# A change to a kernel

A Trainium2 kernel in Tile. Each change is traced through the code before it is run; then its result is given, and at the end why.

## The inputs

The reference program's inputs, by name, type and shape:

~~~text
x: float32 [8, 256, 32, 32]
L0_conv_g1: float32 [256]
L0_conv_b1: float32 [256]
L0_conv_wq: float32 [256, 256]
L0_conv_bq: float32 [256]
L0_conv_wk: float32 [256, 256]
L0_conv_bk: float32 [256]
L0_conv_wv: float32 [1024, 256]
L0_conv_bv: float32 [1024]
L0_conv_wp: float32 [256, 1024]
L0_conv_bp: float32 [256]
L0_conv_g2: float32 [256]
L0_conv_b2: float32 [256]
L0_conv_w1: float32 [1024, 256]
L0_conv_bb1: float32 [1024]
L0_conv_w2: float32 [256, 1024]
L0_conv_bb2: float32 [256]
L1_conv_w1: float32 [64, 256]
L1_conv_bn1_g: float32 [64]
L1_conv_bn1_b: float32 [64]
L1_conv_bn1_m: float32 [64]
L1_conv_bn1_v: float32 [64]
L1_conv_woff: float32 [27, 64, 3, 3]
L1_conv_boff: float32 [27]
L1_conv_w2: float32 [64, 64, 3, 3]
L1_conv_dcn_b: float32 [64]
L1_conv_bn2_g: float32 [64]
L1_conv_bn2_b: float32 [64]
L1_conv_bn2_m: float32 [64]
L1_conv_bn2_v: float32 [64]
L1_conv_w3: float32 [256, 64]
L1_conv_bn3_g: float32 [256]
L1_conv_bn3_b: float32 [256]
L1_conv_bn3_m: float32 [256]
L1_conv_bn3_v: float32 [256]
L2_conv_weights: float32 [256, 256, 3, 3]
L2_conv_gamma: float32 [256]
L2_conv_beta: float32 [256]
L3_conv_w_cv1: float32 [128, 256, 3, 3]
L3_conv_bn1_g: float32 [128]
L3_conv_bn1_b: float32 [128]
L3_conv_bn1_m: float32 [128]
L3_conv_bn1_v: float32 [128]
L3_conv_w_dw: float32 [128, 1, 3, 3]
L3_conv_b_dw: float32 [128]
L3_conv_ln_g: float32 [128]
L3_conv_ln_b: float32 [128]
L3_conv_w_inp: float32 [128, 128]
L3_conv_b_inp: float32 [128]
L3_conv_w_off: float32 [128, 72]
L3_conv_b_off: float32 [72]
L3_conv_w_msk: float32 [128, 36]
L3_conv_b_msk: float32 [36]
L3_conv_w_out: float32 [128, 256]
L3_conv_b_out: float32 [256]
L3_conv_bn2_g: float32 [256]
L3_conv_bn2_b: float32 [256]
L3_conv_bn2_m: float32 [256]
L3_conv_bn2_v: float32 [256]
~~~

## The kernel

This version passes the check below.

~~~python
from contextlib import ExitStack
import concourse.bass as bass
import concourse.tile as tile
from concourse import mybir
from concourse.masks import make_identity
from concourse._compat import with_exitstack
F32 = mybir.dt.float32
BF16 = mybir.dt.bfloat16
I32 = mybir.dt.int32
I16 = mybir.dt.int16
AF = mybir.ActivationFunctionType
ALU = mybir.AluOpType
AX = mybir.AxisListType
PSUM = bass.MemoryType.PSUM
DRAM = bass.MemoryType.DRAM
P = 128
C = 256
H = W = 32
N = H * W
HALF = N // 2
NT = N // P
EPS = 1e-5
NH, KD, HD = 16, 16, 64
DH, HID = NH * HD, 1024
PW = W + 1
PF = 1152
NCH = PF // P
TR = PW * PW
CORNERS = [(0, 0), (0, 1), (1, 0), (1, 1)]
CB = 64
K2 = 9
G3, GC = 4, 32
GK = G3 * K2
_COLS = [
    ("g1", 2), ("b1", 2), ("bq", 4), ("bk", 4), ("bp", 2), ("g2", 2), ("b2", 2), ("bb1", 8), ("bb2", 2),
    ("bn_g", 7), ("bn_b", 7), ("bn_m", 7), ("bn_v", 7),
    ("boff", 1), ("dcn_b", 1), ("gamma", 2), ("beta", 2),
    ("b_dw", 1), ("ln_g", 1), ("ln_b", 1), ("w_dw", 9), ("b_out", 2),
]
COL, NCOL = {}, 0
for _name, _n in _COLS:
    COL[_name] = NCOL
    NCOL += _n
BN_L1A, BN_L1B, BN_L1C, BN_L3A, BN_L3B = 0, 1, 2, 4, 5
def interior(flat, rows=H, row0=0):
    o = (row0 + 1) * PW
    return flat[:, o : o + rows * PW].rearrange("c (r w) -> c r w", w=PW)[:, :, 1 : W + 1]
def tap(flat, t, rows, row0):
    o = (row0 + t // 3) * PW + t % 3
    return flat[:, o : o + rows * PW].rearrange("c (r w) -> c r w", w=PW)[:, :, 0:W]
def pixels(ap):
    return ap.rearrange("c (r w) -> c r w", w=W)
@with_exitstack
def conv_seq_kernel(ctx: ExitStack, tc: tile.TileContext, d: dict, out: bass.AP):
    nc = tc.nc
    x_in = d["x"]
    B = x_in.shape[0]
    const = ctx.enter_context(tc.tile_pool(name="const", bufs=1))
    dram = ctx.enter_context(tc.tile_pool(name="dram", bufs=1, space=DRAM))
    x = const.tile([P, 2, B, N], F32, name="x")
    for b in range(B):
        nc.sync.dma_start(x[:, :, b, :], x_in[b].rearrange("(t p) h w -> p t (h w)", p=P))
    ident = const.tile([P, P], F32, name="ident")
    make_identity(nc, ident)
    eps = const.tile([P, 1], F32, name="eps")
    nc.vector.memset(eps, EPS)
    vec = const.tile([P, NCOL], F32, name="vec")
    nc.scalar.dma_start(vec, d["vec"])
    def col(name, i=0, n=1, p=P):
        o = COL[name] + i
        return vec[:p, o : o + n]
    bn_s = const.tile([P, 7], F32, name="bn_s")
    bn_t = const.tile([P, 7], F32, name="bn_t")
    nc.scalar.activation(bn_s, col("bn_v", 0, 7), AF.Sqrt, bias=eps)
    nc.vector.reciprocal(bn_s, bn_s)
    nc.vector.tensor_mul(bn_s, bn_s, col("bn_g", 0, 7))
    nc.vector.tensor_mul(bn_t, bn_s, col("bn_m", 0, 7))
    nc.vector.tensor_sub(bn_t, col("bn_b", 0, 7), bn_t)
    shift_dcn = const.tile([P, 1], F32, name="shift_dcn")
    nc.vector.tensor_mul(shift_dcn, bn_s[:, BN_L1B : BN_L1B + 1], col("dcn_b"))
    nc.vector.tensor_add(shift_dcn, shift_dcn, bn_t[:, BN_L1B : BN_L1B + 1])
    shift_out = const.tile([P, 2], F32, name="shift_out")
    nc.vector.tensor_mul(shift_out, bn_s[:, BN_L3B : BN_L3B + 2], col("b_out", 0, 2))
    nc.vector.tensor_add(shift_out, shift_out, bn_t[:, BN_L3B : BN_L3B + 2])
    stats = const.tile([P, 3, 2, B * 2, 6], F32, name="stats")
    mv = const.tile([P, 3, 2, 2], F32, name="mv")
    def batch_norm(i, gamma, beta, pre=None):
        for t in range(2):
            nc.vector.bn_aggr(mv[:, i, t, :], stats[:, i, t, :, :].rearrange("p n s -> p (n s)"))
        mean, var = mv[:, i, :, 0], mv[:, i, :, 1]
        s = const.tile([P, 2], F32, name=f"norm_s{i}")
        t_ = const.tile([P, 2], F32, name=f"norm_t{i}")
        if pre is not None:
            nc.vector.tensor_mul(var, var, pre)
            nc.vector.tensor_mul(var, var, pre)
            nc.vector.tensor_mul(mean, mean, pre)
        nc.scalar.activation(s, var, AF.Sqrt, bias=eps)
        nc.vector.reciprocal(s, s)
        nc.vector.tensor_mul(s, s, gamma)
        nc.vector.tensor_mul(t_, mean, s)
        nc.vector.tensor_sub(t_, beta, t_)
        if pre is not None:
            nc.vector.tensor_mul(s, s, pre)
        return s, t_
    with ExitStack() as s0:
        w = s0.enter_context(tc.tile_pool(name="a_w", bufs=1))
        wq = w.tile([P, 2, 512], F32, name="wq")
        nc.sync.dma_start(wq, d["wqT"].rearrange("(t p) o -> p t o", p=P))
        wk = w.tile([P, 2, 512], F32, name="wk")
        nc.sync.dma_start(wk, d["wkT"].rearrange("(t p) o -> p t o", p=P))
        wv = w.tile([P, 2, DH], F32, name="wv")
        nc.sync.dma_start(wv, d["wvT"].rearrange("(t p) o -> p t o", p=P))
        wp = w.tile([P, 8, C], F32, name="wp")
        nc.sync.dma_start(wp, d["wpT"].rearrange("(t p) o -> p t o", p=P))
        bv = w.tile([P, DH], F32, name="bv")
        nc.sync.dma_start(bv, d["bv"].partition_broadcast(P))
        bq4 = w.tile([P, 4], F32, name="bq4")
        nc.vector.tensor_scalar_mul(bq4, col("bq", 0, 4), 4.0)
        yp = s0.enter_context(tc.tile_pool(name="a_y", bufs=1))
        qp = s0.enter_context(tc.tile_pool(name="a_q", bufs=2))
        vp = s0.enter_context(tc.tile_pool(name="a_v", bufs=10))
        op = s0.enter_context(tc.tile_pool(name="a_o", bufs=4))
        ep = s0.enter_context(tc.tile_pool(name="a_e", bufs=3))
        ap = s0.enter_context(tc.tile_pool(name="a_t", bufs=2))
        sp = s0.enter_context(tc.tile_pool(name="a_s", bufs=4))
        ps_s = s0.enter_context(tc.tile_pool(name="ps_s", bufs=2, space=PSUM))
        ps_t = s0.enter_context(tc.tile_pool(name="ps_t", bufs=2, space=PSUM))
        ps_v = s0.enter_context(tc.tile_pool(name="ps_v", bufs=2, space=PSUM))
        for b in range(B):
            for t in range(2):
                for h in range(2):
                    nc.vector.bn_stats(stats[:, 0, t, 2 * b + h, :], x[:, t, b, h * HALF : (h + 1) * HALF])
        s1, t1 = batch_norm(0, col("g1", 0, 2), col("b1", 0, 2))
        def project(b):
            y = yp.tile([P, 2, N], F32, name="y")
            for t in range(2):
                nc.vector.tensor_scalar(y[:, t, :], x[:, t, b, :], s1[:, t : t + 1], t1[:, t : t + 1], ALU.mult, ALU.add)
            return y
        def values(y, half):
            vs = []
            for mt in range(NT):
                ps = ps_s.tile([P, N], F32, name="sc")[:, :512]
                for t in range(2):
                    nc.tensor.matmul(
                        ps, y[:, t, mt * P : (mt + 1) * P], wv[:, t, half * 512 : (half + 1) * 512],
                        start=t == 0, stop=t == 1,
                    )
                v = vp.tile([P, 512], F32, name="v")
                nc.vector.tensor_add(v, ps, bv[:, half * 512 : (half + 1) * 512])
                vs.append(v)
            return vs
        def queries_keys(y, g):
            q = qp.tile([P, N], F32, name="q")
            k = qp.tile([P, N], F32, name="k")
            for dst, wt, scale, bias in ((q, wq, 4.0, bq4[:, g : g + 1]), (k, wk, 1.0, col("bk", g))):
                ps = ps_s.tile([P, N], F32, name="sc")
                for h in range(2):
                    for t in range(2):
                        nc.tensor.matmul(
                            ps[:, h * HALF : (h + 1) * HALF], wt[:, t, g * P : (g + 1) * P], y[:, t, h * HALF : (h + 1) * HALF],
                            start=t == 0, stop=t == 1,
                        )
                nc.scalar.activation(dst, ps, AF.Identity, bias=bias, scale=scale)
            return q, k
        def softmax(q, k, j, nt):
            r = slice(32 * j, 32 * j + KD)
            ps = ps_s.tile([P, N], F32, name="sc")
            for h in range(2):
                nc.tensor.matmul(
                    ps[:, h * HALF : (h + 1) * HALF], q[r, nt * P : (nt + 1) * P], k[r, h * HALF : (h + 1) * HALF],
                    start=True, stop=True,
                )
            nmax = sp.tile([P, 1], F32, name="nmax")
            nc.vector.tensor_reduce(nmax, ps, AX.X, ALU.max, negate=True)
            e = ep.tile([P, N], F32, name="e")
            total = sp.tile([P, 1], F32, name="total")
            nc.scalar.activation(e, ps, AF.Exp, bias=nmax, accum_out=total)
            nc.vector.reciprocal(total, total)
            nc.vector.tensor_scalar_mul(e, e, total)
            return e
        def attend(q, k, vs, g):
            os_ = []
            for pair in range(2):
                o = op.tile([P, N], F32, name="o")
                for h in range(2):
                    av = ps_v.tile([P, 512], F32, name="av")
                    for e in range(2):
                        j = 2 * pair + e
                        vc = slice(((4 * g + j) % 8) * HD, ((4 * g + j) % 8 + 1) * HD)
                        at = ap.tile([P, NT, HALF], F32, name="at")
                        for tt in range(4):
                            sm = softmax(q, k, j, 4 * h + tt)
                            for i in range(2):
                                ps = ps_t.tile([P, 512], F32, name="tr")
                                for mt in range(4):
                                    m0 = (4 * i + mt) * P
                                    nc.tensor.transpose(ps[:, mt * P : (mt + 1) * P], sm[:, m0 : m0 + P], ident)
                                dst = at[:, 4 * i : 4 * i + 4, tt * P : (tt + 1) * P]
                                src = ps.rearrange("p (m n) -> p m n", n=P)
                                if i == 0:
                                    nc.scalar.copy(dst, src)
                                else:
                                    nc.vector.tensor_copy(dst, src)
                        for mt in range(NT):
                            nc.tensor.matmul(
                                av[e * HD : (e + 1) * HD, :], vs[mt][:, vc], at[:, mt, :], start=mt == 0, stop=mt == NT - 1,
                            )
                    nc.vector.tensor_copy(o[:, h * HALF : (h + 1) * HALF], av)
                os_.append(o)
            return os_
        def add_projected(b, g, os_):
            for t in range(2):
                for h in range(2):
                    ps = ps_s.tile([P, N], F32, name="sc")[:, :512]
                    for i in range(2):
                        nc.tensor.matmul(
                            ps, wp[:, 2 * g + i, t * P : (t + 1) * P], os_[i][:, h * HALF : (h + 1) * HALF], start=i == 0, stop=i == 1,
                        )
                    xs = x[:, t, b, h * HALF : (h + 1) * HALF]
                    if g == 0:
                        nc.vector.scalar_tensor_tensor(xs, ps, col("bp", t), xs, ALU.add, ALU.add)
                    else:
                        nc.vector.tensor_add(xs, ps, xs)
                    if g == 3:
                        nc.vector.bn_stats(stats[:, 1, t, 2 * b + h, :], xs)
        for b in range(B):
            y = project(b)
            for g in range(4):
                if g % 2 == 0:
                    vs = values(y, g // 2)
                q, k = queries_keys(y, g)
                add_projected(b, g, attend(q, k, vs, g))
    with ExitStack() as s1_:
        w = s1_.enter_context(tc.tile_pool(name="b_w", bufs=1))
        w1 = w.tile([P, 2, HID], F32, name="w1")
        nc.sync.dma_start(w1, d["w1T"].rearrange("(t p) o -> p t o", p=P))
        w2 = w.tile([P, 8, C], F32, name="w2")
        nc.sync.dma_start(w2, d["w2T"].rearrange("(t p) o -> p t o", p=P))
        c1 = w.tile([P, 2, CB], F32, name="c1")
        nc.sync.dma_start(c1, d["l1_w1T"].rearrange("(t p) o -> p t o", p=P))
        c3 = w.tile([CB, C], F32, name="c3")
        nc.sync.dma_start(c3, d["l1_w3T"])
        woff = w.tile([CB, 9, 27], F32, name="woff")
        nc.sync.dma_start(woff, d["l1_woff"])
        wd = w.tile([P, 5, CB], F32, name="wd")
        nc.sync.dma_start(wd[:, 0:4, :], d["l1_w2"][0:512].rearrange("(t p) o -> p t o", p=P))
        nc.sync.dma_start(wd[0:CB, 4, :], d["l1_w2"][512:576])
        grid = w.tile([P, NT, K2, 2], F32, name="grid1")
        nc.sync.dma_start(grid, d["grid1"])
        h1s = [w.tile([CB, PF], F32, name=f"h1_{i}") for i in range(2)]
        for t in h1s:
            nc.gpsimd.memset(t, 0.0)
        sb = s1_.enter_context(tc.tile_pool(name="b_sb", bufs=2))
        hp = s1_.enter_context(tc.tile_pool(name="b_h", bufs=10))
        one = s1_.enter_context(tc.tile_pool(name="b_one", bufs=1))
        gp = s1_.enter_context(tc.tile_pool(name="b_g", bufs=3))
        pp = s1_.enter_context(tc.tile_pool(name="b_ps", bufs=8, space=PSUM))
        def bank():
            return pp.tile([P, 512], F32, name="ps")
        s2, t2 = batch_norm(1, col("g2", 0, 2), col("b2", 0, 2))
        def mlp(b):
            for h in range(2):
                cols = slice(h * HALF, (h + 1) * HALF)
                y = sb.tile([P, 2, HALF], F32, name="y2")
                for t in range(2):
                    nc.vector.tensor_scalar(y[:, t, :], x[:, t, b, cols], s2[:, t : t + 1], t2[:, t : t + 1], ALU.mult, ALU.add)
                hid = []
                for ht in range(8):
                    ps = bank()
                    for t in range(2):
                        nc.tensor.matmul(ps, w1[:, t, ht * P : (ht + 1) * P], y[:, t, :], start=t == 0, stop=t == 1)
                    hh = hp.tile([P, HALF], F32, name="hid")
                    nc.scalar.activation(hh, ps, AF.Relu, bias=col("bb1", ht))
                    nc.vector.tensor_scalar_min(hh, hh, 6.0)
                    hid.append(hh)
                for t in range(2):
                    ps = bank()
                    for ht in range(8):
                        nc.tensor.matmul(ps, w2[:, ht, t * P : (t + 1) * P], hid[ht], start=ht == 0, stop=ht == 7)
                    xs = x[:, t, b, cols]
                    nc.vector.scalar_tensor_tensor(xs, ps, col("bb2", t), xs, ALU.add, ALU.add)
        def corners(pool, wpool, pos, mask, npts, order):
            shape = [P, NT, npts, 2]
            nc.vector.tensor_scalar(pos, pos, -1.0, float(H), ALU.max, ALU.min)
            near = pool.tile(shape, I32, name="near")
            nc.vector.tensor_copy(near, pos)
            low = pool.tile(shape, F32, name="low")
            nc.vector.tensor_copy(low, near)
            over = pool.tile(shape, F32, name="over")
            nc.vector.tensor_tensor(over, low, pos, ALU.is_gt)
            nc.vector.tensor_sub(low, low, over)
            nc.vector.tensor_scalar_min(low, low, float(H - 1))
            hi = over
            nc.vector.tensor_sub(hi, pos, low)
            lo = pos
            nc.vector.tensor_scalar(lo, hi, -1.0, 1.0, ALU.mult, ALU.add)
            iy, ix = order
            cell = pool.tile([P, NT, npts], F32, name="cell")
            nc.vector.scalar_tensor_tensor(cell, low[:, :, :, iy], float(PW), low[:, :, :, ix], ALU.mult, ALU.add)
            wts = wpool.tile([P, NT, npts, 4], F32, name="wts")
            wm = pool.tile([P, NT, npts], F32, name="wm")
            for dy, wy in ((0, lo), (1, hi)):
                nc.vector.tensor_mul(wm, wy[:, :, :, iy], mask)
                for dx, wx in ((0, lo), (1, hi)):
                    nc.vector.tensor_mul(wts[:, :, :, 2 * dy + dx], wm, wx[:, :, :, ix])
            return cell, wts
        def l1_front(b):
            h1 = h1s[b % 2]
            for h in range(2):
                ps = bank()
                for t in range(2):
                    nc.tensor.matmul(ps[:CB, :], c1[:, t, :], x[:, t, b, h * HALF : (h + 1) * HALF], start=t == 0, stop=t == 1)
                nc.scalar.activation(
                    interior(h1, H // 2, h * H // 2), pixels(ps[:CB, :]), AF.Relu,
                    bias=bn_t[:CB, BN_L1A : BN_L1A + 1], scale=bn_s[:CB, BN_L1A : BN_L1A + 1],
                )
            v = sb.tile([P, NCH, CB], F32, name="v1")
            for c0, c1_ in ((0, 8), (8, NCH)):
                ps = bank()
                for ch in range(c0, c1_):
                    nc.tensor.transpose(ps[:, (ch - c0) * CB : (ch - c0 + 1) * CB], h1[:, ch * P : (ch + 1) * P], ident[:CB, :CB])
                nc.vector.tensor_copy(v[:, c0:c1_, :].rearrange("p a c -> p (a c)"), ps[:, : (c1_ - c0) * CB])
            table = dram.tile([TR, 4 * CB], F32, name=f"table1_{b}")
            for i, (dy, dx) in enumerate(CORNERS):
                shift = dy * PW + dx
                write_table(table[:, i * CB : (i + 1) * CB], v, shift)
            offc = one.tile([27, N], F32, name="offc")
            for h in range(2):
                ps = bank()
                for k in range(9):
                    nc.tensor.matmul(
                        ps[:27, :], woff[:, k, :], tap(h1, k, H // 2, h * H // 2), start=k == 0, stop=k == 8,
                    )
                nc.scalar.activation(offc[:, h * HALF : (h + 1) * HALF], ps[:27, :], AF.Identity, bias=col("boff", p=27))
            ps = bank()
            for t in range(NT):
                nc.tensor.transpose(ps[:, t * 27 : (t + 1) * 27], offc[:, t * P : (t + 1) * P], ident[:27, :27])
            off = ps[:, : NT * 27].rearrange("p (t o) -> p t o", o=27)
            mask = one.tile([P, NT, K2], F32, name="mask")
            nc.scalar.activation(mask, off[:, :, 18:27], AF.Sigmoid)
            pos = one.tile([P, NT, K2, 2], F32, name="pos")
            nc.vector.tensor_add(pos, off[:, :, 0:18].rearrange("p t (k i) -> p t k i", i=2), grid)
            cell, wts = corners(one, sb, pos, mask, K2, (0, 1))
            idx = sb.tile([P, NT, K2], I32, name="idx")
            nc.vector.tensor_scalar_add(idx, cell, float(PW + 1))
            return table, idx, wts
        def write_table(dst, v, shift):
            nc.sync.dma_start(dst[0 : P - shift], v[shift:P, 0, :])
            body = dst[P - shift : (NCH - 1) * P - shift]
            nc.sync.dma_start(body.rearrange("(t p) c -> p t c", p=P), v[:, 1 : NCH - 1, :])
            tail = (NCH - 1) * P - shift
            nc.sync.dma_start(dst[tail:TR], v[0 : TR - tail, NCH - 1, :])
        def l1_back(b, table, idx, wts):
            for h in range(2):
                st = one.tile([P, 5, HALF], F32, name="st")
                for tt in range(4):
                    t = 4 * h + tt
                    g = gp.tile([P, K2, 4 * CB], F32, name="g")
                    for k in range(K2):
                        nc.gpsimd.indirect_dma_start(
                            out=g[:, k, :], out_offset=None, in_=table,
                            in_offset=bass.IndirectOffsetOnAxis(ap=idx[:, t, k : k + 1], axis=0),
                        )
                    gv = g.rearrange("p k (q c) -> p (k q) c", c=CB)
                    wt = wts[:, t].rearrange("p k q -> p (k q)").unsqueeze(2).to_broadcast([P, K2 * 4, CB])
                    nc.vector.tensor_mul(gv, gv, wt)
                    s = sb.tile([P, K2, CB], F32, name="samp")
                    nc.vector.tensor_reduce(s, g.rearrange("p k (q c) -> p k c q", c=CB), AX.X, ALU.add)
                    sf = s.rearrange("p k c -> p (k c)")
                    ps = bank()
                    for i in range(4):
                        nc.tensor.transpose(ps[:, i * P : (i + 1) * P], sf[:, i * P : (i + 1) * P], ident)
                    ps2 = bank()
                    nc.tensor.transpose(ps2[:CB, :P], sf[:, 512:576], ident)
                    nc.scalar.copy(st[:, 0:4, tt * P : (tt + 1) * P], ps.rearrange("p (i n) -> p i n", n=P))
                    nc.scalar.copy(st[:CB, 4, tt * P : (tt + 1) * P], ps2[:CB, :P])
                ps = bank()
                for i in range(5):
                    r = P if i < 4 else CB
                    nc.tensor.matmul(ps[:CB, :], wd[:r, i, :], st[:r, i, :], start=i == 0, stop=i == 4)
                h2 = sb.tile([CB, HALF], F32, name="h2")
                nc.scalar.activation(h2, ps[:CB, :], AF.Relu, bias=shift_dcn[:CB], scale=bn_s[:CB, BN_L1B : BN_L1B + 1])
                for t in range(2):
                    ps = bank()
                    nc.tensor.matmul(ps, c3[:, t * P : (t + 1) * P], h2, start=True, stop=True)
                    xs = x[:, t, b, h * HALF : (h + 1) * HALF]
                    i = BN_L1C + t
                    nc.vector.scalar_tensor_tensor(xs, ps, bn_s[:, i : i + 1], xs, ALU.mult, ALU.add)
                    nc.vector.tensor_scalar(xs, xs, bn_t[:, i : i + 1], 0.0, ALU.add, ALU.max)
        ahead = None
        for b in range(B):
            mlp(b)
            front = l1_front(b)
            if ahead is not None:
                l1_back(b - 1, *ahead)
            ahead = front
        l1_back(B - 1, *ahead)
    with ExitStack() as s2_:
        w = s2_.enter_context(tc.tile_pool(name="c_w", bufs=1))
        sb = s2_.enter_context(tc.tile_pool(name="c_sb", bufs=2))
        pp = s2_.enter_context(tc.tile_pool(name="c_ps", bufs=6, space=PSUM))
        ones = w.tile([P, 1], F32, name="ones")
        nc.vector.memset(ones, 1.0)
        ws = w.tile([P, 2, 9, C], BF16, name="ws")
        acc = w.tile([P, 2, B, N], I16, name="acc")
        scaling = w.tile([P, 2], F32, name="scaling")
        ps_a = [pp.tile([P, 1], F32, name="psa", bufs=2) for _ in range(2)]
        for t in range(2):
            wf = sb.tile([P, 9, C], F32, name="wf")
            nc.sync.dma_start(wf, d["l2_w"][t * P : (t + 1) * P])
            nc.scalar.activation(ws[:, t], wf, AF.Sign)
            nc.scalar.activation(wf, wf, AF.Abs)
            for o in range(2):
                for k in range(9):
                    nc.tensor.matmul(
                        ps_a[o], wf[:, k, o * P : (o + 1) * P], ones, start=t == 0 and k == 0, stop=t == 1 and k == 8,
                    )
        for o in range(2):
            nc.vector.tensor_scalar_mul(scaling[:, o : o + 1], ps_a[o], 1.0 / (9 * C))
        xbs = [w.tile([P, 2, PF], BF16, name=f"xb{i}") for i in range(2)]
        for t in xbs:
            nc.gpsimd.memset(t, 0.0)
        for b in range(B):
            xb = xbs[b % 2]
            for t in range(2):
                nc.scalar.activation(interior(xb[:, t, :]), pixels(x[:, t, b, :]), AF.Sign)
            for o in range(2):
                for h in range(2):
                    ps = pp.tile([P, 512], F32, name="ps")
                    n = 0
                    for t in range(2):
                        for k in range(9):
                            nc.tensor.matmul(
                                ps, ws[:, t, k, o * P : (o + 1) * P], tap(xb[:, t, :], k, H // 2, h * H // 2),
                                start=n == 0, stop=n == 17,
                            )
                            n += 1
                    nc.vector.bn_stats(stats[:, 2, o, 2 * b + h, :], ps)
                    nc.scalar.copy(acc[:, o, b, h * HALF : (h + 1) * HALF], ps)
        s3, t3 = batch_norm(2, col("gamma", 0, 2), col("beta", 0, 2), pre=scaling)
        for b in range(B):
            for t in range(2):
                xs = x[:, t, b, :]
                nc.vector.scalar_tensor_tensor(xs, acc[:, t, b, :], s3[:, t : t + 1], xs, ALU.mult, ALU.add)
                nc.vector.tensor_scalar_add(xs, xs, t3[:, t : t + 1])
    with ExitStack() as s3_:
        w = s3_.enter_context(tc.tile_pool(name="d_w", bufs=1))
        wc = w.tile([P, 2, 9, P], F32, name="wc")
        nc.sync.dma_start(wc, d["l3_wcv1"].rearrange("(t p) k o -> p t k o", p=P))
        winp = w.tile([P, P], F32, name="winp")
        nc.sync.dma_start(winp, d["l3_winp"])
        wom = w.tile([P, 3 * GK], F32, name="wom")
        nc.sync.dma_start(wom, d["l3_wom"])
        wout = w.tile([P, C], F32, name="wout")
        nc.sync.dma_start(wout, d["l3_wout"])
        binp = w.tile([1, P], F32, name="binp")
        nc.sync.dma_start(binp, d["l3_binp"].unsqueeze(0))
        inside = w.tile([1, PF], F32, name="inside")
        nc.sync.dma_start(inside, d["inside"].unsqueeze(0))
        bom = w.tile([P, 3 * GK], F32, name="bom")
        nc.sync.dma_start(bom, d["l3_bom"].partition_broadcast(P))
        grid = w.tile([P, NT, GK, 2], F32, name="grid3")
        nc.sync.dma_start(grid, d["grid3"])
        first = w.tile([P, GK], F32, name="first")
        nc.sync.dma_start(first, d["first"].partition_broadcast(P))
        mean_w = w.tile([P, P], F32, name="mean_w")
        nc.vector.memset(mean_w, 1.0 / P)
        xpad = w.tile([P, 2, PF], F32, name="xpad")
        nc.gpsimd.memset(xpad, 0.0)
        h3s = [w.tile([P, PF], F32, name=f"h3_{i}") for i in range(2)]
        for t in h3s:
            nc.gpsimd.memset(t, 0.0)
        sb = s3_.enter_context(tc.tile_pool(name="d_sb", bufs=2))
        one = s3_.enter_context(tc.tile_pool(name="d_one", bufs=1))
        gp = s3_.enter_context(tc.tile_pool(name="d_g", bufs=6))
        pp = s3_.enter_context(tc.tile_pool(name="d_ps", bufs=8, space=PSUM))
        def bank3():
            return pp.tile([P, 512], F32, name="ps")
        def l3_front(b):
            for t in range(2):
                nc.scalar.copy(interior(xpad[:, t, :]), pixels(x[:, t, b, :]))
            h3 = h3s[b % 2]
            for h in range(2):
                ps = bank3()
                n = 0
                for t in range(2):
                    for k in range(9):
                        nc.tensor.matmul(
                            ps, wc[:, t, k, :], tap(xpad[:, t, :], k, H // 2, h * H // 2), start=n == 0, stop=n == 17,
                        )
                        n += 1
                nc.scalar.activation(
                    interior(h3, H // 2, h * H // 2), pixels(ps), AF.Silu,
                    bias=bn_t[:, BN_L3A : BN_L3A + 1], scale=bn_s[:, BN_L3A : BN_L3A + 1],
                )
            v = sb.tile([P, NCH, P], F32, name="v3")
            for c0 in range(0, NCH, 4):
                c1_ = min(c0 + 4, NCH)
                ps = bank3()
                for ch in range(c0, c1_):
                    dst = ps[:, (ch - c0) * P : (ch - c0 + 1) * P]
                    nc.tensor.matmul(dst, h3[:, ch * P : (ch + 1) * P], winp, start=True, stop=False)
                    nc.tensor.matmul(dst, inside[:, ch * P : (ch + 1) * P], binp, start=False, stop=True)
                nc.vector.tensor_copy(v[:, c0:c1_, :].rearrange("p a c -> p (a c)"), ps[:, : (c1_ - c0) * P])
            table = dram.tile([G3 * TR, 4 * GC], F32, name=f"table3_{b}")
            for g in range(G3):
                for i, (dy, dx) in enumerate(CORNERS):
                    write_table(table[g * TR : (g + 1) * TR, i * GC : (i + 1) * GC], v[:, :, g * GC : (g + 1) * GC], dy * PW + dx)
            dw = one.tile([P, N], F32, name="dw")
            dwv = pixels(dw)
            nc.vector.tensor_scalar(dwv, tap(h3, 0, H, 0), col("w_dw", 0), col("b_dw"), ALU.mult, ALU.add)
            for k in range(1, 9):
                nc.vector.scalar_tensor_tensor(dwv, tap(h3, k, H, 0), col("w_dw", k), dwv, ALU.mult, ALU.add)
            ge = one.tile([P, N], F32, name="ge")
            for h in range(2):
                cols = slice(h * HALF, (h + 1) * HALF)
                ps = bank3()
                nc.tensor.matmul(ps, mean_w, dw[:, cols], start=True, stop=True)
                nc.vector.tensor_sub(dw[:, cols], dw[:, cols], ps)
                sq = sb.tile([P, HALF], F32, name="sq")
                nc.scalar.activation(sq, dw[:, cols], AF.Square)
                ps = bank3()
                nc.tensor.matmul(ps, mean_w, sq, start=True, stop=True)
                nc.scalar.activation(sq, ps, AF.Sqrt, bias=eps)
                nc.vector.reciprocal(sq, sq)
                nc.vector.tensor_mul(dw[:, cols], dw[:, cols], sq)
            nc.scalar.activation(ge, dw, AF.Gelu, bias=col("ln_b"), scale=col("ln_g"))
            om = one.tile([P, NT, 3 * GK], F32, name="om")
            for h in range(2):
                ps = bank3()
                for t in range(4):
                    nc.tensor.matmul(
                        ps[:, t * 108 : (t + 1) * 108], ge[:, (4 * h + t) * P : (4 * h + t + 1) * P], wom, start=True, stop=True,
                    )
                nc.vector.tensor_add(
                    om[:, 4 * h : 4 * h + 4, :], ps[:, :432].rearrange("p (t o) -> p t o", o=108),
                    bom.unsqueeze(1).to_broadcast([P, 4, 108]),
                )
            mask = one.tile([P, NT, GK], F32, name="mask")
            top = one.tile([P, NT, G3], F32, name="top")
            for t in range(NT):
                mt = om[:, t, 2 * GK :].rearrange("p (g k) -> p g k", k=K2)
                nc.vector.tensor_reduce(top[:, t, :], mt, AX.X, ALU.max)
                nc.vector.tensor_sub(
                    mask[:, t, :].rearrange("p (g k) -> p g k", k=K2), mt, top[:, t, :].unsqueeze(2).to_broadcast([P, G3, K2]),
                )
            nc.scalar.activation(mask, mask, AF.Exp)
            mv_ = mask.rearrange("p t (g k) -> p (t g) k", k=K2)
            tv = top.rearrange("p t g -> p (t g)")
            nc.vector.tensor_reduce(tv, mv_, AX.X, ALU.add)
            nc.vector.reciprocal(tv, tv)
            nc.vector.tensor_mul(mv_, mv_, tv.unsqueeze(2).to_broadcast([P, NT * G3, K2]))
            pos = one.tile([P, NT, GK, 2], F32, name="pos")
            nc.vector.tensor_add(pos, om[:, :, 0 : 2 * GK].rearrange("p t (k i) -> p t k i", i=2), grid)
            cell, wts = corners(one, sb, pos, mask, GK, (1, 0))
            idx = sb.tile([P, NT, GK], I32, name="idx")
            nc.vector.tensor_add(idx, cell, first.unsqueeze(1).to_broadcast([P, NT, GK]))
            return table, idx, wts
        def l3_back(b, table, idx, wts):
            for h in range(2):
                psT = bank3()
                for tt in range(4):
                    t = 4 * h + tt
                    o = sb.tile([P, G3, GC], F32, name="o")
                    for g in range(G3):
                        gt = gp.tile([P, K2, 4 * GC], F32, name="g")
                        for k in range(K2):
                            nc.gpsimd.indirect_dma_start(
                                out=gt[:, k, :], out_offset=None, in_=table,
                                in_offset=bass.IndirectOffsetOnAxis(ap=idx[:, t, g * K2 + k : g * K2 + k + 1], axis=0),
                            )
                        gv = gt.rearrange("p k (q c) -> p (k q) c", c=GC)
                        wt = wts[:, t, g * K2 : (g + 1) * K2, :].rearrange("p k q -> p (k q)")
                        nc.vector.tensor_mul(gv, gv, wt.unsqueeze(2).to_broadcast([P, K2 * 4, GC]))
                        nc.vector.tensor_reduce(o[:, g, :], gv.rearrange("p n c -> p c n"), AX.X, ALU.add)
                    nc.tensor.transpose(psT[:, tt * P : (tt + 1) * P], o.rearrange("p g c -> p (g c)"), ident)
                oT = sb.tile([P, HALF], F32, name="oT")
                nc.scalar.copy(oT, psT)
                res = sb.tile([P, 2, HALF], F32, name="res")
                for t in range(2):
                    ps = bank3()
                    nc.tensor.matmul(ps, wout[:, t * P : (t + 1) * P], oT, start=True, stop=True)
                    i = BN_L3B + t
                    nc.scalar.activation(res[:, t, :], ps, AF.Silu, bias=shift_out[:, t : t + 1], scale=bn_s[:, i : i + 1])
                nc.vector.tensor_add(res, res, x[:, :, b, h * HALF : (h + 1) * HALF])
                nc.sync.dma_start(
                    out[b].rearrange("(t p) h w -> p t (h w)", p=P)[:, :, h * HALF : (h + 1) * HALF], res,
                )
        ahead = l3_front(0)
        for b in range(B):
            front = l3_front(b + 1) if b + 1 < B else None
            l3_back(b, *ahead)
            ahead = front
def _layout(inputs):
    import numpy as np
    i = {k: np.asarray(v) for k, v in inputs.items()}
    l0 = {k[8:]: v for k, v in i.items() if k.startswith("L0_conv_")}
    l1 = {k[8:]: v for k, v in i.items() if k.startswith("L1_conv_")}
    l2 = {k[8:]: v for k, v in i.items() if k.startswith("L2_conv_")}
    l3 = {k[8:]: v for k, v in i.items() if k.startswith("L3_conv_")}
    f = np.float32
    def heads32(a):
        p = np.zeros((NH, 32) + a.shape[1:], f)
        p[:, :KD] = a.reshape((NH, KD) + a.shape[1:])
        return p.reshape((NH * 32,) + a.shape[1:])
    def cols(a, n):
        p = np.zeros(n * P, f)
        p[: a.size] = a
        return p.reshape(n, P).T
    def folded(letter):
        return np.concatenate(
            [cols(l1["bn1_" + letter], 1), cols(l1["bn2_" + letter], 1), cols(l1["bn3_" + letter], 2),
             cols(l3["bn1_" + letter], 1), cols(l3["bn2_" + letter], 2)], 1)
    packed = {
        "g1": cols(l0["g1"], 2), "b1": cols(l0["b1"], 2), "bq": cols(heads32(l0["bq"]), 4), "bk": cols(heads32(l0["bk"]), 4),
        "bp": cols(l0["bp"], 2), "g2": cols(l0["g2"], 2), "b2": cols(l0["b2"], 2), "bb1": cols(l0["bb1"], 8),
        "bb2": cols(l0["bb2"], 2), "bn_g": folded("g"), "bn_b": folded("b"), "bn_m": folded("m"), "bn_v": folded("v"),
        "boff": cols(l1["boff"], 1), "dcn_b": cols(l1["dcn_b"], 1), "gamma": cols(l2["gamma"], 2), "beta": cols(l2["beta"], 2),
        "b_dw": cols(l3["b_dw"], 1), "ln_g": cols(l3["ln_g"], 1), "ln_b": cols(l3["ln_b"], 1),
        "w_dw": l3["w_dw"].reshape(P, 9), "b_out": cols(l3["b_out"], 2),
    }
    pix = np.arange(N).reshape(NT, P).T
    row, column = pix // W, pix % W
    k = np.arange(K2)
    grid1 = np.stack([row[:, :, None] - 1 + k // 3, column[:, :, None] - 1 + k % 3], -1).astype(f)
    grid3 = np.stack([column[:, :, None] - 1 + k // 3, row[:, :, None] - 1 + k % 3], -1).astype(f)
    inside = np.zeros(PF, f)
    inside[: 34 * PW].reshape(34, PW)[1:33, 1:33] = 1.0
    first = (np.repeat(np.arange(G3), K2) * TR + PW + 1).astype(f)
    a = {
        "x": i["x"],
        "wqT": heads32(l0["wq"]).T, "wkT": heads32(l0["wk"]).T, "wvT": l0["wv"].T, "wpT": l0["wp"].T,
        "bv": l0["bv"], "w1T": l0["w1"].T, "w2T": l0["w2"].T,
        "l1_w1T": l1["w1"].T, "l1_w3T": l1["w3"].T,
        "l1_woff": l1["woff"].reshape(27, CB, 9).transpose(1, 2, 0),
        "l1_w2": l1["w2"].reshape(CB, CB, 9).transpose(2, 1, 0).reshape(9 * CB, CB),
        "l2_w": l2["weights"].reshape(C, C, 9).transpose(1, 2, 0),
        "l3_wcv1": l3["w_cv1"].reshape(P, C, 9).transpose(1, 2, 0),
        "l3_winp": l3["w_inp"], "l3_binp": l3["b_inp"],
        "l3_wom": np.concatenate([l3["w_off"], l3["w_msk"]], 1), "l3_bom": np.concatenate([l3["b_off"], l3["b_msk"]]),
        "l3_wout": l3["w_out"],
        "vec": np.concatenate([packed[name] for name, _ in _COLS], 1),
        "grid1": grid1, "grid3": np.tile(grid3, (1, 1, G3, 1)), "inside": inside, "first": first,
    }
    return {name: np.ascontiguousarray(v) for name, v in a.items()}
def kernel(**inputs):
    import concourse.bacc as bacc
    from concourse.bass_utils import run_bass_kernel_spmd
    nc = bacc.Bacc("TRN2", target_bir_lowering=False, num_devices=1)
    arrays, aps = {}, {}
    for name, a in _layout(inputs).items():
        arrays[f"in_{name}"] = a
        aps[name] = nc.dram_tensor(f"in_{name}", a.shape, mybir.dt.from_np(a.dtype), kind="ExternalInput").ap()
    shape = arrays["in_x"].shape
    out = nc.dram_tensor("out_0", shape, F32, kind="ExternalOutput").ap()
    with tile.TileContext(nc) as tc:
        conv_seq_kernel(tc, aps, out)
    r = run_bass_kernel_spmd(nc, [arrays], core_ids=[0])
    return r.results[0]["out_0"]
~~~

## The check

Each version is built for the chip and then run in the instruction-level simulator with its race detector on. The run must end, and the outputs must be finite and agree with the reference within bounds. A version can fail by a data race, a semaphore race, a deadlock, NaN or inf, wrong values, a read of memory that it has not written, or a refusal by the build. The simulator fills memory that was never written with NaN and refuses most reads of bytes that still belong to an earlier tile. Tile gives a tile its slot at its first write; tiles of one tag take their slots in the order in which the code first writes them, while other ready work may be reordered; a deadlock over slots is found when the kernel is built.

## Change 1, to the kernel above

~~~diff
--- before.py
+++ after.py
@@ -116,120 +116,228 @@
         nc.sync.dma_start(bv, d["bv"].partition_broadcast(P))
         bq4 = w.tile([P, 4], F32, name="bq4")
         nc.vector.tensor_scalar_mul(bq4, col("bq", 0, 4), 4.0)
+        row16 = w.tile([P, 1], F32, name="row16")
+        nc.vector.tensor_add(row16, ident[:, 16:17], ident[:, 48:49])
+        nc.vector.tensor_add(row16, row16, ident[:, 80:81])
+        nc.vector.tensor_add(row16, row16, ident[:, 112:113])
+        bk1 = w.tile([P, 4], F32, name="bk1")
+        nc.vector.tensor_add(bk1, col("bk", 0, 4), row16.to_broadcast([P, 4]))
+        ones = w.tile([P, HD], F32, name="ones_a")
+        nc.vector.memset(ones, 1.0)
+        nms = [w.tile([P, 4, P], F32, name=f"nm{i}") for i in range(2)]
+        for t in nms:
+            nc.gpsimd.memset(t, 0.0)
         yp = s0.enter_context(tc.tile_pool(name="a_y", bufs=1))
         qp = s0.enter_context(tc.tile_pool(name="a_q", bufs=2))
-        vp = s0.enter_context(tc.tile_pool(name="a_v", bufs=10))
+        vp = s0.enter_context(tc.tile_pool(name="a_v", bufs=2))
         op = s0.enter_context(tc.tile_pool(name="a_o", bufs=4))
-        ep = s0.enter_context(tc.tile_pool(name="a_e", bufs=3))
-        ap = s0.enter_context(tc.tile_pool(name="a_t", bufs=2))
-        sp = s0.enter_context(tc.tile_pool(name="a_s", bufs=4))
+        ep = s0.enter_context(tc.tile_pool(name="a_e", bufs=6))
+        ap = s0.enter_context(tc.tile_pool(name="a_t", bufs=4))
+        sp = s0.enter_context(tc.tile_pool(name="a_s", bufs=2))
         ps_s = s0.enter_context(tc.tile_pool(name="ps_s", bufs=2, space=PSUM))
-        ps_t = s0.enter_context(tc.tile_pool(name="ps_t", bufs=2, space=PSUM))
+        ps_p = s0.enter_context(tc.tile_pool(name="ps_p", bufs=2, space=PSUM))
         ps_v = s0.enter_context(tc.tile_pool(name="ps_v", bufs=2, space=PSUM))
         for b in range(B):
             for t in range(2):
                 for h in range(2):
                     nc.vector.bn_stats(stats[:, 0, t, 2 * b + h, :], x[:, t, b, h * HALF : (h + 1) * HALF])
         s1, t1 = batch_norm(0, col("g1", 0, 2), col("b1", 0, 2))
-        def project(b):
+        def bank():
+            return ps_p.tile([P, 512], F32, name="pb")
+        ys, qks, vss, outs = {}, {}, {}, {}
+        def normed(b):
             y = yp.tile([P, 2, N], F32, name="y")
             for t in range(2):
                 nc.vector.tensor_scalar(y[:, t, :], x[:, t, b, :], s1[:, t : t + 1], t1[:, t : t + 1], ALU.mult, ALU.add)
-            return y
-        def values(y, half):
-            vs = []
-            for mt in range(NT):
-                ps = ps_s.tile([P, N], F32, name="sc")[:, :512]
-                for t in range(2):
-                    nc.tensor.matmul(
-                        ps, y[:, t, mt * P : (mt + 1) * P], wv[:, t, half * 512 : (half + 1) * 512],
-                        start=t == 0, stop=t == 1,
-                    )
-                v = vp.tile([P, 512], F32, name="v")
-                nc.vector.tensor_add(v, ps, bv[:, half * 512 : (half + 1) * 512])
-                vs.append(v)
-            return vs
-        def queries_keys(y, g):
+            ys[b] = y
+        def project_qk(b, g):
             q = qp.tile([P, N], F32, name="q")
             k = qp.tile([P, N], F32, name="k")
-            for dst, wt, scale, bias in ((q, wq, 4.0, bq4[:, g : g + 1]), (k, wk, 1.0, col("bk", g))):
-                ps = ps_s.tile([P, N], F32, name="sc")
+            qks[b, g] = q, k
+            def piece(dst, wt, scale, bias, h):
+                cols = slice(h * HALF, (h + 1) * HALF)
+                ps = bank()
+                for t in range(2):
+                    nc.tensor.matmul(ps, wt[:, t, g * P : (g + 1) * P], ys[b][:, t, cols], start=t == 0, stop=t == 1)
+                nc.scalar.activation(dst[:, cols], ps, AF.Identity, bias=bias, scale=scale)
+            for dst, wt, scale, bias in ((q, wq, 4.0, bq4[:, g : g + 1]), (k, wk, 1.0, bk1[:, g : g + 1])):
                 for h in range(2):
+                    yield piece(dst, wt, scale, bias, h)
+        def project_v(b, g):
+            v = vp.tile([P, NT, 256], F32, name="v")
+            vss[b, g] = v
+            def piece(i):
+                ps = bank()
+                for mt in (2 * i, 2 * i + 1):
                     for t in range(2):
                         nc.tensor.matmul(
-                            ps[:, h * HALF : (h + 1) * HALF], wt[:, t, g * P : (g + 1) * P], y[:, t, h * HALF : (h + 1) * HALF],
-                            start=t == 0, stop=t == 1,
+                            ps[:, (mt % 2) * 256 : (mt % 2 + 1) * 256], ys[b][:, t, mt * P : (mt + 1) * P],
+                            wv[:, t, g * 256 : (g + 1) * 256], start=t == 0, stop=t == 1,
                         )
-                nc.scalar.activation(dst, ps, AF.Identity, bias=bias, scale=scale)
-            return q, k
-        def softmax(q, k, j, nt):
+                nc.vector.tensor_add(
+                    v[:, 2 * i : 2 * i + 2, :], ps.rearrange("p (m c) -> p m c", c=256),
+                    bv[:, g * 256 : (g + 1) * 256].unsqueeze(1).to_broadcast([P, 2, 256]),
+                )
+            for i in range(4):
+                yield piece(i)
+        maxima = {}
+        def score_max(m, j, s):
+            b, g, h = m
+            q, k = qks[b, g]
+            if m not in maxima:
+                maxima[m] = sp.tile([P, 4, 4, 2], F32, name="pm")
+            qt, kh = s // 2, s % 2
+            ps = bank()
             r = slice(32 * j, 32 * j + KD)
-            ps = ps_s.tile([P, N], F32, name="sc")
-            for h in range(2):
+            q0 = h * HALF + qt * P
+            nc.tensor.matmul(ps, q[r, q0 : q0 + P], k[r, kh * HALF : (kh + 1) * HALF], start=True, stop=True)
+            nc.vector.tensor_reduce(maxima[m][:, qt, j, kh : kh + 1], ps, AX.X, ALU.max)
+        def enter_max(m):
+            b, g, h = m
+            q, _ = qks[b, g]
+            nm = nms[h]
+            nc.vector.tensor_reduce(nm[:, :, 16::32], maxima.pop(m), AX.X, ALU.max, negate=True)
+            ps = bank()
+            for qt in range(4):
+                nc.tensor.transpose(ps[:, qt * P : (qt + 1) * P], nm[:, qt, :], ident)
+            qh = q[:, h * HALF : (h + 1) * HALF]
+            nc.vector.tensor_add(qh, ps, qh)
+        es = {}
+        def exps(m, kt, pair):
+            b, g, h = m
+            q, k = qks[b, g]
+            ps = ps_s.tile([P, 2, HALF], F32, name="sc")
+            for e in range(2):
+                r = slice(32 * (2 * pair + e), 32 * (2 * pair + e) + 32)
                 nc.tensor.matmul(
-                    ps[:, h * HALF : (h + 1) * HALF], q[r, nt * P : (nt + 1) * P], k[r, h * HALF : (h + 1) * HALF],
-                    start=True, stop=True,
-                )
-            nmax = sp.tile([P, 1], F32, name="nmax")
-            nc.vector.tensor_reduce(nmax, ps, AX.X, ALU.max, negate=True)
-            e = ep.tile([P, N], F32, name="e")
-            total = sp.tile([P, 1], F32, name="total")
-            nc.scalar.activation(e, ps, AF.Exp, bias=nmax, accum_out=total)
-            nc.vector.reciprocal(total, total)
-            nc.vector.tensor_scalar_mul(e, e, total)
-            return e
-        def attend(q, k, vs, g):
-            os_ = []
+                    ps[:, e, :], k[r, kt * P : (kt + 1) * P], q[r, h * HALF : (h + 1) * HALF], start=True, stop=True,
+                )
+                if e == 0:
+                    yield
+            e = ep.tile([P, 2, HALF], F32, name="e")
+            nc.scalar.activation(e, ps, AF.Exp)
+            es[m, kt, pair] = e
+            yield
+        avs, sums = {}, {}
+        def attend(m, kt, pair):
+            b, g, h = m
+            if kt == 0:
+                avs[m, pair] = ps_v.tile([P, HALF], F32, name="av")
+            av, e = avs[m, pair], es[m, kt, pair]
+            for i in range(2):
+                j = 2 * pair + i
+                nc.tensor.matmul(
+                    av[i * HD : (i + 1) * HD, :], vss[b, g][:, kt, j * HD : (j + 1) * HD], e[:, i, :],
+                    start=kt == 0, stop=kt == NT - 1,
+                )
+            if kt == 1:
+                sums[m, pair] = ap.tile([P, 2, HALF], F32, name="esum")
+                nc.gpsimd.tensor_add(sums[m, pair], es.pop((m, 0, pair)), es.pop((m, 1, pair)))
+            elif kt > 1:
+                nc.gpsimd.tensor_add(sums[m, pair], sums[m, pair], es.pop((m, kt, pair)))
+            if kt == NT - 1:
+                if h == 0:
+                    outs[b, g, pair] = op.tile([P, N], F32, name="o")
+                nc.scalar.copy(outs[b, g, pair][:, h * HALF : (h + 1) * HALF], avs.pop((m, pair)))
+        rows = {}
+        def total(m):
+            ps = bank()
+            for j in range(4):
+                nc.tensor.matmul(ps[32 * j : 32 * j + 32, :], ones[:, 0:32], sums[m, j // 2][:, j % 2, :], start=True, stop=True)
+            r = sp.tile([P, HALF], F32, name="r")
+            for i in range(4):
+                cols = slice(i * P, (i + 1) * P)
+                nc.vector.reciprocal(r[:, cols], ps[:, cols])
+            rows[m] = r
+        def scale(m, pair):
+            b, g, h = m
+            ps = bank()
+            for i in range(2):
+                j = 32 * (2 * pair + i)
+                nc.tensor.matmul(ps[i * HD : (i + 1) * HD, :], ones[j : j + 1, :], rows[m][j : j + 1, :], start=True, stop=True)
+            o = outs[b, g, pair][:, h * HALF : (h + 1) * HALF]
+            nc.vector.tensor_mul(o, ps, o)
+        def add_projected(b, g, t, h):
+            ps = bank()
+            for i in range(2):
+                nc.tensor.matmul(
+                    ps, wp[:, 2 * g + i, t * P : (t + 1) * P], outs[b, g, i][:, h * HALF : (h + 1) * HALF],
+                    start=i == 0, stop=i == 1,
+                )
+            xs = x[:, t, b, h * HALF : (h + 1) * HALF]
+            if g == 0:
+                nc.vector.scalar_tensor_tensor(xs, ps, col("bp", t), xs, ALU.add, ALU.add)
+            else:
+                nc.vector.tensor_add(xs, ps, xs)
+            if g == 3:
+                nc.vector.bn_stats(stats[:, 1, t, 2 * b + h, :], xs)
+        groups = [(b, g) for b in range(B) for g in range(4)]
+        blocks = [(b, g, h) for b, g in groups for h in range(2)]
+        nblk = len(blocks)
+        steps = NT * nblk
+        AHEAD = NT + 2
+        def next_group(b, g):
+            i = groups.index((b, g)) + 1
+            return groups[i] if i < len(groups) else None
+        work = {}
+        def plan(t, f):
+            work.setdefault(t, []).append(f)
+        def stepper(gen):
+            return lambda: next(gen)
+        for n, m in enumerate(blocks):
+            b, g, h = m
+            t0 = n * NT
+            nxt = next_group(b, g)
+            if nxt and h == 0:
+                if nxt[1] == 0:
+                    plan(t0, lambda b=nxt[0]: normed(b))
+                gen = project_qk(*nxt)
+                for i in range(4):
+                    plan(t0 + i, stepper(gen))
+            if nxt and h == 1:
+                gen = project_v(*nxt)
+                for i in range(4):
+                    plan(t0 + 2 + i, stepper(gen))
+            plan(t0 + NT + 2, lambda m=m: total(m))
             for pair in range(2):
-                o = op.tile([P, N], F32, name="o")
-                for h in range(2):
-                    av = ps_v.tile([P, 512], F32, name="av")
-                    for e in range(2):
-                        j = 2 * pair + e
-                        vc = slice(((4 * g + j) % 8) * HD, ((4 * g + j) % 8 + 1) * HD)
-                        at = ap.tile([P, NT, HALF], F32, name="at")
-                        for tt in range(4):
-                            sm = softmax(q, k, j, 4 * h + tt)
-                            for i in range(2):
-                                ps = ps_t.tile([P, 512], F32, name="tr")
-                                for mt in range(4):
-                                    m0 = (4 * i + mt) * P
-                                    nc.tensor.transpose(ps[:, mt * P : (mt + 1) * P], sm[:, m0 : m0 + P], ident)
-                                dst = at[:, 4 * i : 4 * i + 4, tt * P : (tt + 1) * P]
-                                src = ps.rearrange("p (m n) -> p m n", n=P)
-                                if i == 0:
-                                    nc.scalar.copy(dst, src)
-                                else:
-                                    nc.vector.tensor_copy(dst, src)
-                        for mt in range(NT):
-                            nc.tensor.matmul(
-                                av[e * HD : (e + 1) * HD, :], vs[mt][:, vc], at[:, mt, :], start=mt == 0, stop=mt == NT - 1,
-                            )
-                    nc.vector.tensor_copy(o[:, h * HALF : (h + 1) * HALF], av)
-                os_.append(o)
-            return os_
-        def add_projected(b, g, os_):
-            for t in range(2):
-                for h in range(2):
-                    ps = ps_s.tile([P, N], F32, name="sc")[:, :512]
-                    for i in range(2):
-                        nc.tensor.matmul(
-                            ps, wp[:, 2 * g + i, t * P : (t + 1) * P], os_[i][:, h * HALF : (h + 1) * HALF], start=i == 0, stop=i == 1,
-                        )
-                    xs = x[:, t, b, h * HALF : (h + 1) * HALF]
-                    if g == 0:
-                        nc.vector.scalar_tensor_tensor(xs, ps, col("bp", t), xs, ALU.add, ALU.add)
-                    else:
-                        nc.vector.tensor_add(xs, ps, xs)
-                    if g == 3:
-                        nc.vector.bn_stats(stats[:, 1, t, 2 * b + h, :], xs)
-        for b in range(B):
-            y = project(b)
-            for g in range(4):
-                if g % 2 == 0:
-                    vs = values(y, g // 2)
-                q, k = queries_keys(y, g)
-                add_projected(b, g, attend(q, k, vs, g))
+                plan(t0 + NT + 3, lambda m=m, pair=pair: scale(m, pair))
+            if h == 1:
+                for i in range(4):
+                    plan(t0 + NT + 4 + i, lambda b=b, g=g, i=i: add_projected(b, g, i % 2, i // 2))
+        def find_max(v, js):
+            n, s = divmod(v, NT)
+            if n < nblk:
+                for j in js:
+                    score_max(blocks[n], j, s)
+                    yield
+        def step(t):
+            nxt = divmod(t + 1, NT)
+            for pair in range(2):
+                mm = find_max(t + AHEAD, (2, 3) if pair == 0 else (0, 1))
+                if 0 <= t + 1 < steps:
+                    st = exps(blocks[nxt[0]], nxt[1], pair)
+                    next(st)
+                    next(mm, None)
+                    next(st)
+                    next(mm, None)
+                else:
+                    for _ in mm:
+                        pass
+                if 0 <= t < steps:
+                    attend(blocks[t // NT], t % NT, pair)
+            for f in work.pop(t, ()):
+                f()
+            v = t + AHEAD
+            if v % NT == 0 and 0 < v // NT <= nblk:
+                enter_max(blocks[v // NT - 1])
+        with tc.manual_schedule(engines={mybir.EngineType.PE, mybir.EngineType.Activation, mybir.EngineType.DVE, mybir.EngineType.Pool}):
+            normed(0)
+            for _ in project_qk(0, 0):
+                pass
+            for _ in project_v(0, 0):
+                pass
+            for t in range(-AHEAD, steps + NT):
+                step(t)
     with ExitStack() as s1_:
         w = s1_.enter_context(tc.tile_pool(name="b_w", bufs=1))
         w1 = w.tile([P, 2, HID], F32, name="w1")
~~~

### Trace

1. The diff, hunk by hunk.
 - Setup: `row16`, `bk1`, `ones` (name ones_a) and two `nms` tiles of [P,4,P] go into pool a_w.
 - Pools: vp becomes 2 slots of [P,8,256], ep 6 of [P,2,512], ap 4 ("esum"), sp 2 ("pm", "r"). ps_t becomes ps_p ("pb").
 - Functions: `project_qk`, `project_v`, `score_max`, `enter_max`, `exps`, `attend`, `total`, `scale` and `add_projected` replace the old softmax and transposes.
 - Driver: `plan`/`step`, run inside `tc.manual_schedule` for PE, Activation, DVE and Pool.

2. Space. In PSUM, "sc" is [P,2,512] fp32, two banks times 2 = 4; "pb" takes 2 and "av" 2, so exactly 8 banks. In SBUF per partition, nms add 4 KiB, ep 12, sp about 4; vp falls 4 and ap falls 16. Growth is near zero.

3. Does folding the maximum into the product give the right score? `heads32` pads heads to 32 rows, so rows 16..31 of q and k are zero after projection. `row16` sums ident columns 16, 48, 80, 112, giving ones at those partitions, so `bk1` makes k's row 16 of each head equal 1. `enter_max` writes the negated maximum to `nm[:, :, 16::32]`, which is 4 columns for 4 heads, matching `maxima` [P,4,4,2] reduced to [P,4,4]. The transpose moves the four values to rows 16, 48, 80, 112 and `nc.vector.tensor_add(qh, ps, qh)` adds them. `exps` contracts 32 rows: 4·q·k + 1·(−max). The other `nm` columns are zero from the memset, so every transposed byte is written and rows 0..15 of q keep their values. `score_max` contracts 16 rows only. The arithmetic agrees.

4. Is the maximum complete when entered? AHEAD = 10. At t = −10, v = 0 and block 0 starts; v = 7 falls at t = −3. Pair 0 supplies heads 2,3 and pair 1 heads 0,1, with s//2 the query tile and s%2 the key half, so 32 entries are written. At t = −2, v = 8: block 1's first scores, then `enter_max(blocks[0])`. `exps` for block 0, kt 0 is at t = −1. Generally, entry is at 8n−2 and first use at 8n−1. Two "pm" tiles are live at that moment and bufs is 2. No loss.

5. Are q, k, v and y ready, and their slots free? Group i has t0 = 16i. Next q,k pieces come at 16i..16i+3 (four yields, four `next`), and the next group's scores start at 16i+6. Group i−1's q,k were last read by `exps` at step 16i−2, so two slots suffice. Next v is at 16i+10..13; group i−1's v was last read at 16i−1. The y pool has one slot: `normed(b+1)` is planned at the start of block (b,3,0), while the last reader of y(b), `project_v` for (b,3), ran during block (b,2,1). The normed x[b+1] has not been changed, since `add_projected` touches only x[b].

6. Could ep run out under a fixed order? e(0,·) is held until kt = 1. In step t = 1, `exps(2,0)` makes five live tiles, then `attend(1,0)` reads and pops two, then `exps(2,1)` follows. The maximum is five of six. esum: block n's two are read by `total` at t0+10, while block n+1's two begin at t0+9, so four live with four slots; block n+2 begins at t0+17. "o": group i is first written at 16i+7 and last read at 16i+23; group i+1 begins at 16i+23, four live, four slots; group i+2 is at 16i+39.

7. av has two slots. For block n+1, kt 0, PE waits for `nc.scalar.copy` issued at kt = 7 one step earlier; the ACT exps ahead of that copy depend on earlier matmuls and, for their `e` slots, on earlier GpSimd adds. Each "pb" tile is filled and consumed before the next call. Every slot wait thus points back in trace order, so keeping that order on all four engines creates no cycle.

8. Accumulation in shared banks. `attend` now keeps two groups open in one av bank: partitions 0..63 and 64..127, each `start=kt == 0`. The Trainium skill's PSUM page states that start clears written-bits per bank and per 32-partition quadrant, and that groups in different quadrants are independent. The ranges share no quadrant. In `project_v` two groups share quadrants, but the first is finished before the second starts, and clearing bits leaves data. `total` writes four separate quadrants.

9. Row tiles: do two of them write one bank together? In `exps`, heads use different row tiles, but `ps[:, e, :]` is 2 KiB per e, one bank each. In `scale`, K = 1 matmuls at rows j and j+32 write `ps[i * HD : (i + 1) * HD, :]` of one bank, partitions 0..63 and 64..127. The PSUM page quotes a vendor guide that different row tiles must not access one bank at the same time, while its measured collision is per bank × quadrant, each bank in each partition being a separate RAM. These outputs share no byte and no quadrant. A strict per-bank check would object; the measured rule would not. This stays the leading doubt.

10. Operand legality. Operand starts 0/32/64/96 with K = 1 or 32 are permitted by the TensorE page, as are the output starts. GpSimd adds only SBUF tiles. `scale`'s multiply, `enter_max`'s add and `add_projected` have one PSUM input each. K and M match: ones[:,0:32] with [128,512] gives [32,512]; ones[j:j+1,:] gives [64,512].

11. Sums and output. esum over kt, reduced over 128 partitions by ones, gives each head's denominator on 32 rows; `reciprocal` fills all 512 columns of r. `scale` spreads row 32·head over 64 partitions, matching o's layout; wp index 2g+i matches heads 4g+2i. For h = 1, scale is at 16i+19 and projection at 16i+20..23. The last block ends at steps+7, inside `range(-AHEAD, steps + NT)`. Rebinding `bank`, `w` and `ones` happens only after these closures have run.

12. Weighing: no certain fault. `tc.manual_schedule`'s body is not printed; the order given to it is a consistent one. The riskiest new access is `scale`'s pair of matmuls into one bank, closed by `i * HD`, which puts them in different quadrants. A pass is forecast, with a bank conflict next.

Verdict before the run: it passes the check (chance of passing: 77 in 100).

### Result

The version passed the check. It also gave the right result on a Trainium2 chip.

## Why change 1 passed

A near version read memory that it had not written, or went out of bounds:

~~~text
RuntimeError: Attempt to read data for psum tensor pb_720 (id: 127) accessed memory that's potentially conflicting with
  - pb_708 (line 146, id: 125)
~~~

From that version to this one:

~~~diff
--- before.py
+++ after.py
@@ -244,9 +244,9 @@
             ps = bank()
             for j in range(4):
-                nc.tensor.matmul(ps[32 * j : 32 * j + 1, :], ones[:, 0:1], sums[m, j // 2][:, j % 2, :], start=True, stop=True)
+                nc.tensor.matmul(ps[32 * j : 32 * j + 32, :], ones[:, 0:32], sums[m, j // 2][:, j % 2, :], start=True, stop=True)
             r = sp.tile([P, HALF], F32, name="r")
             for i in range(4):
                 cols = slice(i * P, (i + 1) * P)
-                nc.vector.reciprocal(r[0:97, cols], ps[0:97, cols])
+                nc.vector.reciprocal(r[:, cols], ps[:, cols])
             rows[m] = r
         def scale(m, pair):
~~~

The easiest place to break was `total`. It takes a "pb" tile from `bank()`, which has two slots, and must write every byte that the later `reciprocal` reads. The line that keeps it right is `nc.tensor.matmul(ps[32 * j : 32 * j + 32, :], ones[:, 0:32], ...)`: for j = 0..3 it writes partitions 0..31, 32..63, 64..95 and 96..127, all 128, over 512 columns, so `nc.vector.reciprocal(r[:, cols], ps[:, cols])` reads only this tile's data.

In the near version, `ps[32 * j : 32 * j + 1, :]` wrote only partitions 0, 32, 64 and 96, while `ps[0:97, cols]` read 97 partitions. The other 93 still belonged to an earlier tile of the slot. The message fits: reading `pb_720` met bytes of `pb_708`, both of tag "pb"; that `pb_720` is the tile of `total` is likely, since only these lines differ.

The rule comes from the stated check and the message: most reads of bytes that still belong to an earlier tile are refused, and the message shows one such refusal. The widened reciprocal also fills all of `r`, though `scale` reads only rows 0, 32, 64 and 96 of it.

The trace in hindsight. The forecast was right. Step 11 decided it: "gives each head's denominator on 32 rows; `reciprocal` fills all 512 columns of r" states the covering fact, though without naming the refusal it avoids. Step 12 ranked another access, `scale`'s two matmuls in one bank, as riskiest; the result settles that doubt of step 9, as the version passed the check and was right on the chip. The counts in steps 2, 4, 5, 6 and 11 hold when recounted: 8 PSUM banks, entry at 8n−2, five of six e tiles. Step 7 and the close of step 12 rest on the unprinted body of `tc.manual_schedule`.

To carry over. When a change makes matmuls write a few partitions of a reused PSUM tile and one wide instruction then reads it, count the partitions written against those read: every byte read must have been written in this tile.
